# A change to a kernel

A Trainium2 kernel in raw Bass. Each change is traced through the code before it is run; then its result is given, and at the end why.

## The inputs

From the reference program:

~~~python
kernel_name = 'mk_decoder_postln_d1_seqx_r8_991e30'
~~~

The reference program's inputs, by name, type and shape:

~~~text
x: float32 [64, 128, 128]
ctx_768: float32 [64, 77, 96]
mask_BxS2_bf1: bool [64, 77]
L0_attn_W_qkv: float32 [128, 384]
L0_attn_b_qkv: float32 [384]
L0_attn_W_proj: float32 [128, 128]
L0_attn_b_proj: float32 [128]
L0_xattn_Wq: float32 [128, 128]
L0_xattn_Wk: float32 [96, 128]
L0_xattn_Wv: float32 [96, 128]
L0_xattn_Wo: float32 [128, 128]
L0_ffn_phi_w: float32 [2048, 128]
L0_ffn_phi_b: float32 [2048]
L0_ffn_expert_w: float32 [64, 128, 128]
L0_ffn_expert_b: float32 [64, 128]
~~~

## The kernel

This version passes the check below. Parts that the changes do not touch are left out, as marked.

~~~python
from contextlib import ExitStack
import numpy as np
import concourse.bass as bass
from concourse import mybir
ALU = mybir.AluOpType
ACT = mybir.ActivationFunctionType
X = mybir.AxisListType.X
F32 = mybir.dt.float32
F32R = mybir.dt.float32r
F16 = mybir.dt.float16
BF16 = mybir.dt.bfloat16
U8 = mybir.dt.uint8
B, S, D = 64, 128, 128
TOKENS = B * S
J, JP, CD = 77, 78, 96
# ... lines 16 to 32 left out
def reach(eng, sem, value):
    if not isinstance(value, int) or value > 0:
        eng.wait_ge(sem, value)
class Store:
    def __init__(self, nc, ctx, stage):
        self.nc, self.ctx, self.stage = nc, ctx, stage
    def sb(self, name, shape, dt=F32):
        return self.ctx.enter_context(self.nc.sbuf_tensor(f"{self.stage}_{name}", shape, dt))
    def ps(self, name, shape, dt=F32):
        return self.ctx.enter_context(self.nc.psum_tensor(f"{self.stage}_{name}", shape, dt))
    def sem(self, name):
        return self.ctx.enter_context(self.nc.semaphore(f"{self.stage}_{name}"))
def setup(nc, io, w):
    with ExitStack() as ctx:
        st = Store(nc, ctx, "setup")
# ... lines 48 to 56 left out
        loaded, cross_loaded, rep, folded, evac = (
            st.sem(n) for n in ("loaded", "cross_loaded", "rep", "folded", "evac"))
# ... lines 59 to 74 left out
        def _(dve):
# ... lines 76 to 80 left out
            for n, c in enumerate((0, 2)):
                dve.tensor_scalar(brep[:, n, :], ones[:], bqkv[:, c:c + 1], None, ALU.mult).then_inc(rep, 1)
# ... lines 83 to 97 left out
        def _(pe):
# ... lines 99 to 101 left out
            pe.matmul(pa[:, 128:256], wT[:, 2, :], wproj[:], start=True, stop=True)
            pe.matmul(pb[:, 0:1], wT[:, 1, :], bqkv[:, 0:1], start=True, stop=True)
            pe.matmul(pb[:, 1:2], wT[:, 0, :], bqkv[:, 1:2], start=True, stop=True)
# ... lines 105 to 110 stand in the diff
    x_in = io["x"].rearrange("(q b s) d -> q s b d", q=4, s=S)
    with ExitStack() as ctx:
        st = Store(nc, ctx, "attn")
        xTg = [st.sb(f"xTg{i}", [128, GB * 128]) for i in range(2)]
        uT = st.sb("uT", [128, 512])
        vp = [st.sb(f"vp{i}", [128, GB, 128]) for i in range(3)]
        rb = st.sb("rb", [128, GB])
        a = [st.sb(f"a{i}", [128, 512]) for i in range(2)]
        band = [st.sb(f"band{i}", [128, 512]) for i in range(6)]
        f2 = [st.sb(f"f2{i}", [128, 512]) for i in range(2)]
# ... lines 121 to 157 stand in the diff
                pool.dma_start(w.xres[:, q * 2048:(q + 1) * 2048].rearrange("s (b d) -> s b d", d=D), x_in[q])\
                    .then_inc(x_loaded[q], 16)
            pool.memset(w.xl[96:128].bitcast(F32), 0.0).then_inc(row_set, 1)
            pool.wait_ge(row_set, 1)
            for i in range(2):
                pool.tensor_copy(w.pack[i][:, :, 0:256], w.fill_row.unsqueeze(2).to_broadcast([128, 4, 256]))
                pool.memset(w.pack[i][:, :, 256:WIDE].bitcast(F32), 0.0).then_inc(w.pack_set, 1)
            for k in STEPS:
                for g in groups(k, 1):
                    pool.wait_ge(band_done, 2 * g + 2)
                    pool.tensor_tensor(band[4][:], band[1][:], band[2][:], ALU.add).then_inc(low_ready, 1)
# ... lines 169 to 180 stand in the diff
                reach(sync, s_made, g - 1)
                sync.dma_start(xTg[g % 2][:], io["xT"][:, residual(g)]).then_inc(xT_loaded[g % 2], 16)
                if g == 1:
                    sync.wait_ge(fill_made, 1)
                    sync.dma_start(w.fill_by_batch, w.fills[:]).then_inc(w.fill_stored, 16)
            for r in range(3):
# ... lines 187 to 197 stand in the diff
                    reach(pe, uT_ready, g)
                    pe.matmul(psU[:], w.m[:], xTg[g % 2][:], start=True, stop=True).then_inc(u_made, 1)
                    reach(pe, v_ready, g)
                    reach(pe, rb_ready, g)
                    for b in range(GB):
# ... lines 203 to 215 stand in the diff
                    for b in range(GB):
# ... lines 217 to 222 stand in the diff
                    for b in range(GB):
                        c = slice(b * 128, (b + 1) * 128)
                        ins = pe.matmul(psS[:, c], uT[:, c], xTg[g % 2][:, c], start=True, stop=True)
                    ins.then_inc(s_made, 1)
                for g in groups(k, 2):
                    pe.wait_ge(pT_ready, g + 1)
                    pe.wait_ge(v_ready, g + 1)
                    reach(pe, mv_ready, g - 1)
                    for b in range(GB):
# ... lines 232 to 264 stand in the diff
                    reach(act, f_ready, g - 1)
                    for b in range(GB):
# ... lines 267 to 272 stand in the diff
                    reach(act, mv_ready, g - 1)
                    for b in range(GB):
                        c = slice(b * 128, (b + 1) * 128)
# ... lines 276 to 285 stand in the diff
            dve.memset(w.fills[:, J:JP], -FILL)
            dve.tensor_scalar(w.fills[:, 0:J], w.mask[:], 1.0, FILL, ALU.subtract, ALU.mult).then_inc(fill_made, 1)
            for k in STEPS:
                for g in groups(k, 1):
                    dve.wait_ge(a_ready, g + 1)
                    reach(dve, mult_ready, g)
                    av = a[g % 2][:]
                    dve.tensor_scalar(band[0][:], av, T_095, 2.0, ALU.is_gt, ALU.add).then_inc(top_done, 1)
                    dve.tensor_scalar(band[1][:], av, T_025, -1.4, ALU.is_lt, ALU.mult)
                    dve.wait_ge(top_done, g + 1)
# ... lines 296 to 306 stand in the diff
                    dve.tensor_scalar(rb[:].rearrange("p (i b) -> p i b", i=2), V[:, :, :, 128], w.beta[:], SCALE,
                                      ALU.add, ALU.mult).then_inc(rb_ready, 1)
                    reach(dve, o_made, g - 2)
# ... lines 310 to 339 stand in the diff
                    for b in range(GB):
                        c = slice(b * 128, (b + 1) * 128)
                        ins = dve.tensor_tensor_reduce(out=f2[g % 2][:, c], in0=band[5][:, c], in1=av[:, c], scale=1.0,
                                                       scalar=-FILL, op0=ALU.mult, op1=ALU.max, accum_out=mx[:, b:b + 1])
                    ins.then_inc(mx_done, 1)
# ... lines 345 to 351 stand in the diff
    query, key = slice(0, 256), slice(256, 256 + 2 * JP)
    sync.dma_start(w.halves[r % 2].rearrange("h p c -> p h c"), w.qk[:].bitcast(F32)).then_inc(w.stored, 16)
    sync.wait_ge(w.stored, 16 * (r + 1))
    reach(sync, w.t_made, 2 * r - 2)
    own = w.pack[r % 2][:].bitcast(F32)
    fill = w.fill[r:r + 1].unsqueeze(1).to_broadcast([4, 4, 2 * JP])
    sync.dma_start(own[3:128:32, :, key], fill).then_inc(w.packed[r % 2], 16)
    high, low = (w.halves[r % 2, i].rearrange("(e q) c -> e q c", q=4) for i in range(2))
    for j, cols, src in ((0, slice(0, 256 + 2 * JP), high), (1, query, low), (1, key, high), (2, query, high),
                         (2, key, low)):
        sync.dma_start(own[j:128:4, :, cols], src[:, :, cols]).then_inc(w.packed[r % 2], 16)
def attend_context(nc, io, w):
    PAIRS = B // 2
    HW = 4 * JP
    WIDE = 256 + 2 * JP
    with ExitStack() as ctx:
        st = Store(nc, ctx, "cross")
        cg, c_loaded = w.cg, w.c_loaded
        qk, pack = w.qk, w.pack
        kd = [st.sb(f"kd{i}", [128, 4, 4, JP], F32R) for i in range(2)]
        vd = [st.sb(f"vd{i}", [128, 8, 96]) for i in range(3)]
        mx = [st.sb(f"mx{i}", [128, 128], F32R) for i in range(2)]
        pick = st.sb("pick", [128, 4, JP], F32R)
        mT = st.sb("mT", [128, 128], F32R)
        pT = [st.sb(f"pT{i}", [128, 4, 4, 128]) for i in range(2)]
# ... lines 377 to 381 left out
        stats = st.sb("stats", [128, 6])
        mv = [st.sb(f"mv{i}", [128, 2]) for i in range(2)]
        veps = st.sb("veps", [128, 1])
        rstd = [st.sb(f"rstd{i}", [128, 1]) for i in range(2)]
        psS = st.ps("S", [128, 2, 512])
# ... lines 387 to 389 left out
        psO = st.ps("O", [128, 4, 128])
        by_head = psO[:, 2:4, :].rearrange("t g (x k) -> t (g x) k", k=16)
        psM = st.ps("M", [128, 512])
        QUERY, KEY = slice(0, 256), slice(256, WIDE)
        stored, packed = w.stored, w.packed
        qk_made, high_ready, low_ready, t_made = w.qk_made, w.high_ready, w.low_ready, w.t_made
        kd_ready, v_made, vd_ready = (st.sem(n) for n in ("kd_ready", "v_made", "vd_ready"))
        s_made, mx_ready, m_made, mT_ready, e_low, e_ready, av_made, oS_ready, o_turned, rs_ready, on_ready, on_turned, \
            oT_ready = (
                st.sem(n) for n in ("s_made", "mx_ready", "m_made", "mT_ready", "e_low", "e_ready", "av_made", "oS_ready",
                                    "o_turned", "rs_ready", "on_ready", "on_turned", "oT_ready"))
        pj_made, y_done, st_done, mv_ready, ve_done, rstd_ready, x2_kept, xT_made, xh_ready, xl_ready = (
# ... lines 402 to 408 stand in the diff
        SHARED = B - 5
        def is_batch(n):
            return 0 <= n < B
        def x2_turned(n):
            return banks[:, 0, 0, :] if n < SHARED else psM[:, 0:128]
        def projected(n):
            return [(n + 4) // 2] if n % 2 == 0 and 0 <= n + 4 < B else []
        def valued(n):
            return [(n + 1) // 2] if n % 2 == 1 and 0 <= n + 1 < B else []
        def heads(t):
            return t.rearrange("j c (g a k) -> j (c g) a k", g=2, k=16)[:, :, 0:3:2, :]
        def tokens(n):
            return slice(n * 128, n * 128 + 128)
        @block.sync
        def _(sync):
# ... lines 424 to 429 stand in the diff
                if r == 4:
                    sync.dma_start(w.phi[:], io["phi"].rearrange("(c r) d -> r c d", r=128)).then_inc(w.phi_loaded, 16)
                    sync.dma_start(w.bias[:], io["phi_b"]).then_inc(w.phi_loaded, 16)
                sync.wait_ge(low_ready, r + 1)
                store_and_pack(sync, w, r)
        @block.tensor
        def _(pe):
            held = []
            def take_bank(reader, count):
                for sem, value in held:
                    pe.wait_ge(sem, value)
                held[:] = [(reader, count)]
            def queries_keys(r):
                take_bank(low_ready, r + 1)
                pe.wait_ge(c_loaded[r % 3], 16 * (r // 3 + 1))
                pe.matmul(psM[:, QUERY], w.xqs[:], w.x1T[:, r * 256:(r + 1) * 256], start=True, stop=True)
                pe.matmul(psM[:, KEY], w.xk[:], cg[r % 3][:], start=True, stop=True).then_inc(qk_made, 1)
            def own_values(r):
                take_bank(vd_ready, r + 1)
                for b in range(2):
                    ins = pe.matmul(psM[0:J, b * 128:(b + 1) * 128], cg[r % 3][:, b * JP:b * JP + J], w.xv[:],
                                    start=True, stop=True)
                ins.then_inc(v_made, 1)
            def turn_max(n):
                pe.wait_ge(mx_ready, 2 * n + 2)
                take_bank(mT_ready, n + 1)
                pe.matmul(psM[:, 0:128], mx[n % 2][:], w.neg_ident[:], start=True, stop=True).then_inc(m_made, 1)
            def project(n):
                pe.wait_ge(oT_ready, n + 1)
                take_bank(y_done, n + 1)
                pe.matmul(psM[:, 0:128], oT[n % 2][:], w.xo[:], start=True, stop=True).then_inc(pj_made, 1)
            def turn_x2(n):
# ... lines 462 to 466 left out
                pe.transpose(x2_turned(n), w.xres[:, tokens(n)], w.ident).then_inc(xT_made, 1)
            def scores(n, half):
# ... lines 469 to 477 left out
                ins.then_inc(s_made, 1)
# ... lines 479 to 487 left out
            def shift(n):
# ... lines 489 to 495 left out
            def values(n):
                pe.wait_ge(vd_ready, n // 2 + 1)
# ... lines 498 to 506 left out
                ins.then_inc(av_made, 1)
# ... lines 508 to 512 left out
            def turn_context(n):
                pe.wait_ge(on_ready, n + 1)
                pe.transpose(psO[:, 0, :], on[n % 2][:], w.ident).then_inc(on_turned, 1)
            def turn_weights(c):
                pe.wait_ge(diff_done, c + 1)
                pe.wait_ge(e_ready, B)
                for p in range(4 * c, 4 * c + 4):
# ... lines 520 to 531 stand in the diff
                    scores(n, 1)
                if is_batch(n - 3):
                    project(n - 3)
                if is_batch(n - 5):
# ... lines 536 to 546 stand in the diff
                    turn_context(n - 2)
                if n == B:
                    turn_weights(0)
                    turn_weights(1)
                if n == B + 1:
# ... lines 552 to 554 left out
        def _(act):
            def exponentials(n, half):
                if half == 0:
                    act.wait_ge(t_made, n + 1)
                    reach(act, av_made, n - 1)
                hs = slice(2 * half, 2 * half + 2)
                act.activation(pT[n % 2][0:J, hs, :, :], psP[:, hs, :, :], ACT.Exp)\
                    .then_inc(e_ready if half == 1 else e_low, 1)
            def weights_high(c):
# ... lines 564 to 569 stand in the diff
                if n == B + 1:
                    weights_high(0)
                    weights_high(1)
                if n == B + 2:
# ... lines 574 to 576 left out
                    exponentials(n - 1, 0)
                for r in projected(n):
# ... lines 579 to 590 stand in the diff
                    act.wait_ge(av_made, n - 1)
                    reach(act, o_turned, n - 2)
                    act.copy(oS[:], psO[:, 0:2, :]).then_inc(oS_ready, 1)
                if is_batch(n - 5):
                    act.wait_ge(xT_made, n - 4)
                    act.copy(w.xh[0:127, tokens(n - 5)], x2_turned(n - 5)[0:127]).then_inc(xh_ready, 1)
                if is_batch(n):
# ... lines 598 to 603 stand in the diff
                    act.copy(oT[n % 2][:], psO[:, 0, :]).then_inc(oT_ready, 1)
# ... lines 605 to 613 stand in the diff
                dve.memset(heads(vd[i][:])[:, :, :, 8], 1.0).then_inc(vd_clear, 1)
            def split_low(r):
                dve.wait_ge(high_ready, r + 1)
                dve.tensor_tensor(qk[:, 1, :], psM[:, 0:WIDE], qk[:, 0, :], ALU.subtract)\
                    .then_inc(low_ready, 1)
            def peak(n, half):
                dve.wait_ge(s_made, 2 * n + half + 1)
# ... lines 621 to 625 left out
            def add_residual(n):
                dve.wait_ge(pj_made, n + 1)
                reach(dve, x2_kept, n - 1)
                dve.tensor_tensor(y[n % 2][:], psM[:, 0:128], w.xres[:, tokens(n)], ALU.add).then_inc(y_done, 1)
            def aggregate(n):
                dve.wait_ge(y_done, n + 1)
                dve.bn_stats(stats[:], y[n % 2][:]).then_inc(st_done, 1)
                dve.wait_ge(st_done, n + 1)
                dve.memset(w.scratch[:], 0.0)
                dve.bn_aggr(mv[n % 2][:], stats[:]).then_inc(mv_ready, 1)
            def invert_sums(n):
                dve.wait_ge(o_turned, n + 1)
                reach(dve, on_ready, n)
                dve.reciprocal(rs[:], by_head[:, :, 8]).then_inc(rs_ready, 1)
# ... lines 640 to 643 left out
            def divide(n):
                dve.wait_ge(rs_ready, n + 1)
                reach(dve, on_turned, n - 1)
                dve.tensor_tensor(on[n % 2][:].rearrange("t (x e) -> t x e", e=8), by_head[:, :, 0:8],
                                  rs[:].unsqueeze(2).to_broadcast([128, 16, 8]), ALU.mult).then_inc(on_ready, 1)
            def differences(chunks):
                for c in chunks:
                    p = slice(4 * c, 4 * c + 4)
                    dve.tensor_tensor(w.diff[:, p, 0:127], w.phi[:, p, 0:127],
                                      w.phi[:, p, 127:128].to_broadcast([128, 4, 127]), ALU.subtract)\
                       .then_inc(diff_done, 1)
            def weights_low(c):
# ... lines 656 to 664 stand in the diff
                    aggregate(n - 4)
                if is_batch(n):
                    peak(n, 0)
                for r in projected(n):
# ... lines 669 to 674 stand in the diff
                    low_part(n - 5)
                if n == B + 2:
# ... lines 677 to 680 left out
                if n == B - 1:
                    dve.wait_ge(qk_made, PAIRS)
# ... lines 683 to 692 left out
        def _(pool):
            def clear_weights(i):
                pool.memset(pT[i][64:128], 0.0).then_inc(pT_set, 1)
                pool.wait_ge(pT_set, i + 1)
# ... lines 697 to 705 left out
            def normalise(n):
                pool.wait_ge(mv_ready, n + 1)
                pool.tensor_tensor(veps[:], mv[n % 2][:, 1:2], w.eps[:, 0:1], ALU.add).then_inc(ve_done, 1)
                pool.wait_ge(ve_done, n + 1)
                reach(pool, x2_kept, n - 1)
                pool.tensor_tensor(rstd[n % 2][:], veps[:], w.neg_half[:, 0:1], ALU.pow).then_inc(rstd_ready, 1)
                pool.wait_ge(rstd_ready, n + 1)
                pool.tensor_scalar(w.xres[:, tokens(n)], y[n % 2][:], mv[n % 2][:, 0:1], rstd[n % 2][:],
                                   ALU.subtract, ALU.mult).then_inc(x2_kept, 1)
# ... lines 715 to 720 stand in the diff
                if is_batch(n - 4):
                    normalise(n - 4)
def gather_slots(nc, io, w, psX):
    TILES = TOKENS // 128
    UNITS = 2 * TILES
    KEEPS = 3
    with ExitStack() as ctx:
        st = Store(nc, ctx, "gather")
        mx = [st.sb(f"mx{i}", [128, 2, 16], F32R) for i in range(2)]
        e = [st.sb(f"e{i}", [128, 2, 16, 32]) for i in range(2)]
        rsum = [st.sb(f"rsum{i}", [128, 32]) for i in range(2)]
        rinv = [st.sb(f"rinv{i}", [128, 32]) for i in range(2)]
# ... lines 733 to 739 left out
        x2h_ready, x2l_ready = st.sem("x2h_ready"), st.sem("x2l_ready")
        (l_made, low_max, mx_ready, kept, shifted, e_ready, sum_done, rinv_ready, d_ready, d_read, dh_ready, dl_ready,
         x_made) = (
            st.sem(n) for n in ("l_made", "low_max", "mx_ready", "kept", "shifted", "e_ready", "sum_done", "rinv_ready",
                                "d_ready", "d_read", "dh_ready", "dl_ready", "x_made"))
        stored = [st.sem(f"stored{i}") for i in range(KEEPS)]
# ... lines 746 to 752 left out
        def _(sync):
            sync.dma_start(w.we[:], io["expert_w"].rearrange("n d h -> d n h")).then_inc(w.we_loaded, 16)
            sync.dma_start(w.beT[:], io["expert_bT"]).then_inc(w.be_loaded, 16)
            for u in range(UNITS):
                sync.wait_ge(kept, 2 * u + 2)
                sync.dma_start(w.kept[rows(u), u % 2], keep[u % KEEPS][:]).then_inc(stored[u % KEEPS], 16)
            for i in range(KEEPS):
                sync.wait_ge(stored[i], 16 * len(range(i, UNITS, KEEPS)))
# ... lines 761 to 856 left out
def run_experts(nc, w, psX, mix):
    with ExitStack() as ctx:
        st = Store(nc, ctx, "expert")
        xt = st.sb("xt", [128, 4, 512])
        stats = st.sb("stats", [128, 16, 6])
        mv = st.sb("mv", [128, 16, 2])
        veps = st.sb("veps", [128, 16])
        rstd = st.sb("rstd", [128, 16])
# ... lines 865 to 869 left out
        psT = st.ps("T", [128, 16, 128])
# ... lines 871 to 879 left out
        def _(dve):
# ... lines 881 to 892 left out
            def normalise(c):
                dve.wait_ge(rstd_ready, c + 1)
                dve.wait_ge(w2_ready, 2)
                for k in PARTS[c]:
                    ins = dve.tensor_scalar(n[:, k, :], psT[:, k, :], mv[:, k, 0:1], rstd[:, k:k + 1],
                                            ALU.subtract, ALU.mult)
                ins.then_inc(n_ready, 1)
# ... lines 900 to 998 left out
class Mix:
# ... lines 1000 to 1003 left out
    def __init__(self, nc, ctx, w, psX):
        st = Store(nc, ctx, "mix")
        self.w = w
        self.read = [st.sb(f"read{i}", [128, 2, 16, 32]) for i in range(self.READS)]
        self.high = [st.sb(f"high{i}", [128, 16]) for i in range(2)]
        self.less = [st.sb(f"less{i}", [128, 2, 16, 32]) for i in range(2)]
        self.mx = [st.sb(f"mx{i}", [128, 16], F32R) for i in range(2)]
        self.e = [st.sb(f"e{i}", [128, 16, EXPERTS]) for i in range(2)]
        self.sums = [st.sb(f"sums{i}", [128, 16]) for i in range(2)]
        self.rinv = [st.sb(f"rinv{i}", [128, 16]) for i in range(2)]
        self.cc = [st.sb(f"c{i}", [128, 16, EXPERTS]) for i in range(2)]
        self.psL = [psX[:, 0:2, :], psX[:, 2:4, :]]
        (self.l_made, self.mx_ready, self.shifted, self.lowered, self.high_ready, self.less_ready, self.e_ready,
         self.sum_done, self.rinv_ready, self.c_ready, self.cT_made) = (
            st.sem(n) for n in ("l_made", "mx_ready", "shifted", "lowered", "high_ready", "less_ready", "e_ready",
                                "sum_done", "rinv_ready", "c_ready", "cT_made"))
        self.loaded = [st.sem(f"loaded{i}") for i in range(self.READS)]
# ... lines 1021 to 1032 left out
    def shift(self, pe, t):
# ... lines 1034 to 1048 left out
    def peaks(self, dve, t):
        mx = self.mx[t % 2]
# ... lines 1051 to 1081 left out
def mix_slots(nc, w, mix, out):
    TILES, UNITS, READS, EARLY = mix.TILES, mix.UNITS, mix.READS, mix.EARLY
    with ExitStack() as ctx:
        st = Store(nc, ctx, "last")
        cT = [st.sb(f"cT{i}", [128, 8, 128]) for i in range(2)]
        y = [st.sb(f"y{i}", [128, 128]) for i in range(2)]
        stats = st.sb("stats", [128, 6])
        mv = [st.sb(f"mv{i}", [128, 2]) for i in range(2)]
        veps = st.sb("veps", [128, 1])
        rstd = [st.sb(f"rstd{i}", [128, 1]) for i in range(2)]
        shift = [st.sb(f"shift{i}", [128, 1]) for i in range(2)]
        res = [st.sb(f"res{i}", [128, 2, 128]) for i in range(2)]
        psT = st.ps("T", [128, 8, 128])
# ... lines 1095 to 1097 left out
        y_done, st_done, mv_ready, ve_done, rstd_ready, shift_ready, res_ready = (
            st.sem(n) for n in ("y_done", "st_done", "mv_ready", "ve_done", "rstd_ready", "shift_ready", "res_ready"))
        stored = [st.sem("stored0"), st.sem("stored1")]
# ... lines 1101 to 1143 left out
        def _(act):
            for k in ORDER:
# ... lines 1146 to 1153 left out
                for t in tiles(k, 8):
# ... lines 1155 to 1157 left out
                    act.activation(res[t // 2 % 2][:, t % 2, :], y[t % 2][:], ACT.Identity, bias=shift[t % 2][:],
                                   scale=rstd[t % 2][:]).then_inc(res_ready, 1)
# ... lines 1160 to 1182 left out
        def _(pool):
            for k in ORDER:
# ... lines 1185 to 1191 left out
                for t in tiles(k, 7):
                    pool.wait_ge(mv_ready, t + 1)
                    pool.tensor_tensor(veps[:], mv[t % 2][:, 1:2], w.eps[:, 0:1], ALU.add).then_inc(ve_done, 1)
                    pool.wait_ge(ve_done, t + 1)
                    reach(pool, res_ready, t - 1)
                    pool.tensor_tensor(rstd[t % 2][:], veps[:], w.neg_half[:, 0:1], ALU.pow).then_inc(rstd_ready, 1)
                    pool.wait_ge(rstd_ready, t + 1)
                    pool.tensor_scalar(shift[t % 2][:], mv[t % 2][:, 0:1], -1.0, rstd[t % 2][:], ALU.mult, ALU.mult)\
                        .then_inc(shift_ready, 1)
class Weights:
    pass
def decoder_block(nc, io, out):
    with ExitStack() as ctx:
        st = Store(nc, ctx, "kept")
        w = Weights()
        x1T_space = ExitStack()
        w.xres = st.sb("xres", [128, TOKENS])
# ... lines 1209 to 1211 left out
        w.ident = w.consts[:, C_IDENT:C_ROW]
        w.fill_row = w.consts[:, C_ROW:C_SEL]
        w.sel = w.consts[:, C_SEL:C_OWN]
# ... lines 1215 to 1217 left out
        w.neg_half = st.sb("neg_half", [128, 16])
        w.eps = st.sb("eps", [128, 16])
        w.scratch = st.sb("scratch", [128, 1])
        w.c_loaded = [st.sem(f"c_loaded{i}") for i in range(3)]
        w.mask_loaded, w.fill_stored = st.sem("mask_loaded"), st.sem("fill_stored")
        w.phi_loaded, w.we_loaded, w.be_loaded = (st.sem(n) for n in ("phi_loaded", "we_loaded", "be_loaded"))
        w.phi = st.sb("phi", [128, 16, 128])
        w.bias = st.sb("bias", [128, 16])
        with ExitStack() as first:
            sf = Store(nc, first, "first")
            w.x1T = x1T_space.enter_context(nc.sbuf_tensor("first_x1T", [128, TOKENS], F32, side="right"))
# ... lines 1229 to 1232 left out
            w.xk, w.xv = sf.sb("xk", [CD, 128]), sf.sb("xv", [CD, 128])
            w.mask, w.fills = sf.sb("mask", [B, J], U8), sf.sb("fills", [B, JP])
            fill = nc.dram_tensor("kept_fill", (B, JP), F32, kind="Internal").ap()
            w.fill_by_batch, w.fill = fill, fill.rearrange("(r b) t -> r (b t)", b=2)
            wide = 256 + 2 * JP
            w.qk = sf.sb("qk", [128, 2, wide], F32R)
            w.pack = [sf.sb(f"pack{i}", [128, 4, wide], F32R) for i in range(2)]
            w.halves = nc.dram_tensor("first_halves", (2, 2, 128, wide), F32, kind="Internal").ap()
# ... lines 1241 to 1246 stand in the diff
            over = lambda name, shape: ctx.enter_context(nc.sbuf_tensor(f"over_{name}", shape, F32R, side="right"))
            w.w2h, w.w2l = over("w2h", [128, EXPERTS * MADE]), over("w2l", [128, EXPERTS * MADE])
# ... lines 1249 to 1251 left out
            with nc.sbuf_tensor("over_diff", [128, 16, 128], F32, side="right") as w.diff:
# ... lines 1253 to 1255 left out
        with ExitStack() as banks:
            sl = Store(nc, banks, "slots")
            psX = sl.ps("X", [128, 4, 512])
# ... lines 1259 to 1294 left out
~~~

## The check

Each version is built for the chip and then run in the instruction-level simulator with its race detector on. The run must end, and the outputs must be finite and agree with the reference within bounds. A version can fail by a data race, a semaphore race, a deadlock, NaN or inf, wrong values, a read of memory that it has not written, or a refusal by the build. The simulator fills memory that was never written with NaN and refuses most reads of bytes that still belong to an earlier tile.

## Change 1, to the kernel above

~~~diff
--- before.py
+++ after.py
@@ -105,6 +105,76 @@
             pe.matmul(pb[:, 2:3], brep[:, 0, :], bqkv[:, 1:2], start=True, stop=True)
             pe.matmul(pb[:, 128:256], brep[:, 1, :], wproj[:], start=True, stop=False)
             pe.matmul(pb[:, 128:256], ones[0:1, :], bproj[:], start=False, stop=True).then_inc(folded, 1)
+class FirstNorm:
+    GB = 4
+    LAST = B // GB - 1
+    def __init__(self, sf, w):
+        GB = self.GB
+        self.w = w
+        self.sums = [sf.sb(f"sums{i}", [128, GB]) for i in range(2)]
+        self.rinv = sf.sb("rinv", [128, GB])
+        self.y = [sf.sb(f"y{i}", [128, GB, 128]) for i in range(2)]
+        self.stats = sf.sb("stats", [128, GB, 6])
+        self.mv = [sf.sb(f"mv{i}", [128, GB, 2]) for i in range(2)]
+        self.veps = sf.sb("veps", [128, GB])
+        self.rstd = [sf.sb(f"rstd{i}", [128, GB]) for i in range(2)]
+        self.shift = [sf.sb(f"shift{i}", [128, GB]) for i in range(2)]
+        (self.p_ready, self.o_made, self.y_chain, self.mv_ready, self.pool_chain, self.rstd_ready, self.shift_ready,
+         self.x1_ready, self.x1T_made, self.x1T_kept) = (
+            sf.sem(n) for n in ("p_ready", "o_made", "y_chain", "mv_ready", "pool_chain", "rstd_ready", "shift_ready",
+                                "x1_ready", "x1T_made", "x1T_kept"))
+    def tokens(self, g):
+        return slice(g * 512, (g + 1) * 512)
+    def add_residual(self, dve, g, psO):
+        w, y, mv = self.w, self.y[g % 2], self.mv[g % 2]
+        dve.wait_ge(self.p_ready, g + 1)
+        reach(dve, self.mv_ready, g)
+        dve.reciprocal(self.rinv[:], self.sums[g % 2][:]).then_inc(self.y_chain, 1)
+        dve.wait_ge(self.o_made, g + 1)
+        dve.wait_ge(self.y_chain, 3 * g + 1)
+        reach(dve, self.x1_ready, g - 1)
+        for b in range(self.GB):
+            c = slice(b * 128, (b + 1) * 128)
+            ins = dve.scalar_tensor_tensor(out=y[:, b, :], in0=psO[:, c], scalar=self.rinv[:, b:b + 1],
+                                           in1=w.xres[:, self.tokens(g)][:, c], op0=ALU.mult, op1=ALU.add)
+        ins.then_inc(self.y_chain, 1)
+        dve.wait_ge(self.y_chain, 3 * g + 2)
+        for b in range(self.GB):
+            ins = dve.bn_stats(self.stats[:, b, :], y[:, b, :])
+        ins.then_inc(self.y_chain, 1)
+        dve.wait_ge(self.y_chain, 3 * g + 3)
+        dve.memset(w.scratch[:], 0.0)
+        for b in range(self.GB):
+            ins = dve.bn_aggr(mv[:, b, :], self.stats[:, b, :])
+        ins.then_inc(self.mv_ready, 1)
+    def invert_spread(self, pool, g):
+        w = self.w
+        pool.wait_ge(self.mv_ready, g + 1)
+        pool.tensor_tensor(self.veps[:], self.mv[g % 2][:, :, 1], w.eps[:, 0:self.GB], ALU.add).then_inc(self.pool_chain, 1)
+        pool.wait_ge(self.pool_chain, g + 1)
+        reach(pool, self.x1_ready, g - 1)
+        pool.tensor_tensor(self.rstd[g % 2][:], self.veps[:], w.neg_half[:, 0:self.GB], ALU.pow).then_inc(self.rstd_ready, 1)
+    def find_shift(self, dve, g):
+        dve.wait_ge(self.rstd_ready, g + 1)
+        reach(dve, self.x1_ready, g - 1)
+        dve.scalar_tensor_tensor(out=self.shift[g % 2][:], in0=self.mv[g % 2][:, :, 0], scalar=-1.0,
+                                 in1=self.rstd[g % 2][:], op0=ALU.mult, op1=ALU.mult).then_inc(self.shift_ready, 1)
+    def normalise(self, act, g):
+        act.wait_ge(self.shift_ready, g + 1)
+        for b in range(self.GB):
+            ins = act.activation(self.w.xres[:, self.tokens(g)][:, b * 128:(b + 1) * 128], self.y[g % 2][:, b, :],
+                                 ACT.Identity, bias=self.shift[g % 2][:, b:b + 1], scale=self.rstd[g % 2][:, b:b + 1])
+        ins.then_inc(self.x1_ready, 1)
+    def turn(self, pe, g, bank):
+        pe.wait_ge(self.x1_ready, g + 1)
+        reach(pe, self.x1T_kept, g)
+        for b in range(self.GB):
+            c = slice(b * 128, (b + 1) * 128)
+            ins = pe.transpose(bank[:, c], self.w.xres[:, self.tokens(g)][:, c], self.w.ident)
+        ins.then_inc(self.x1T_made, 1)
+    def keep_turned(self, act, g, bank):
+        act.wait_ge(self.x1T_made, g + 1)
+        act.copy(self.w.x1T[:, self.tokens(g)], bank).then_inc(self.x1T_kept, 1)
 def attention(nc, io, w):
     GB = 4
     GROUPS = B // GB
@@ -121,37 +191,34 @@
         mx = st.sb("mx", [128, GB])
         nb = [st.sb(f"nb{i}", [128, GB]) for i in range(2)]
         pr = [st.sb(f"pr{i}", [128, 512]) for i in range(2)]
-        sums = [st.sb(f"sums{i}", [128, GB]) for i in range(2)]
         pT = [st.sb(f"pT{i}", [128, 512]) for i in range(2)]
-        rinv = st.sb("rinv", [128, GB])
-        y = [st.sb(f"y{i}", [128, GB, 128]) for i in range(2)]
-        stats = st.sb("stats", [128, GB, 6])
-        mv = [st.sb(f"mv{i}", [128, GB, 2]) for i in range(2)]
-        veps = st.sb("veps", [128, GB])
-        rstd = [st.sb(f"rstd{i}", [128, GB]) for i in range(2)]
-        shift = [st.sb(f"shift{i}", [128, GB]) for i in range(2)]
+        norm, LAST = w.norm, w.norm.LAST
+        sums, p_ready, o_made, mv_ready, x1_ready, x1T_kept = (
+            norm.sums, norm.p_ready, norm.o_made, norm.mv_ready, norm.x1_ready, norm.x1T_kept)
+        psV = st.ps("V", [128, 2, 512])
         psU, psS, psT, psX = (st.ps(n, [128, 512]) for n in ("U", "S", "T", "X"))
-        psO = [st.ps(f"O{i}", [128, 512]) for i in range(2)]
-        psV = st.ps("V", [128, 2, 512])
+        last_O, other_O = st.ps("O1", [128, 512]), st.ps("O0", [128, 512])
+        psO = [other_O, last_O]
+        w.last_O = last_O[:]
         V = psV[:, :, 0:258].rearrange("p i (b e) -> p i b e", b=2)
         xT_loaded = [st.sem("xT_loaded0"), st.sem("xT_loaded1")]
         x_loaded = [st.sem(f"x_loaded{q}") for q in range(4)]
-        (u_made, v_made, s_made, uT_ready, v_ready, rb_ready, a_ready, f_ready, p_ready, pT_made, pT_ready,
-         o_made, mv_ready, rstd_ready, shift_ready, x1_ready, x1T_made, x1T_kept, low_ready, mult_ready, band_done, top_done,
-         mx_done, y_chain, pool_chain) = (
+        (u_made, v_made, s_made, uT_ready, v_ready, rb_ready, a_ready, f_ready, pT_made, pT_ready, low_ready, mult_ready,
+         band_done, top_done, mx_done) = (
             st.sem(n) for n in ("u_made", "v_made", "s_made", "uT_ready", "v_ready", "rb_ready", "a_ready",
-                                "f_ready", "p_ready", "pT_made", "pT_ready", "o_made", "mv_ready",
-                                "rstd_ready", "shift_ready", "x1_ready", "x1T_made", "x1T_kept", "low_ready",
-                                "mult_ready", "band_done", "top_done", "mx_done", "y_chain", "pool_chain"))
+                                "f_ready", "pT_made", "pT_ready", "low_ready", "mult_ready", "band_done", "top_done",
+                                "mx_done"))
         fill_made, row_set = st.sem("fill_made"), st.sem("row_set")
         WIDE = 256 + 2 * JP
-        FIRST = range(2)
+        PAIRS = range(2)
         block = ctx.enter_context(nc.Block())
         def residual(g):
             return slice(g * 512, (g + 1) * 512)
         def groups(k, lag):
             return [k - lag] if 0 <= k - lag < GROUPS else []
-        STEPS = range(GROUPS + 5)
+        def but_last(k, lag, left):
+            return [k - lag] if 0 <= k - lag < GROUPS - left else []
+        STEPS = range(GROUPS + 3)
         @block.gpsimd
         def _(pool):
             for q in range(4):
@@ -169,12 +236,8 @@
                     pool.wait_ge(low_ready, g + 1)
                     reach(pool, f_ready, g)
                     pool.tensor_tensor(band[5][:], band[4][:], band[3][:], ALU.add).then_inc(mult_ready, 1)
-                for g in groups(k, 3):
-                    pool.wait_ge(mv_ready, g + 1)
-                    pool.tensor_tensor(veps[:], mv[g % 2][:, :, 1], w.eps[:, 0:GB], ALU.add).then_inc(pool_chain, 1)
-                    pool.wait_ge(pool_chain, g + 1)
-                    reach(pool, x1_ready, g - 1)
-                    pool.tensor_tensor(rstd[g % 2][:], veps[:], w.neg_half[:, 0:GB], ALU.pow).then_inc(rstd_ready, 1)
+                for g in but_last(k, 3, 1):
+                    norm.invert_spread(pool, g)
         @block.sync
         def _(sync):
             for g in range(GROUPS):
@@ -187,11 +250,17 @@
                 sync.dma_start(w.cg[r][:], io["ctxT"][:, r * 2 * JP:(r + 1) * 2 * JP]).then_inc(w.c_loaded[r], 16)
             sync.wait_ge(w.pack_set, 2)
             sync.wait_ge(w.fill_stored, 16)
-            for r in FIRST:
-                sync.wait_ge(w.low_ready, r + 1)
-                store_and_pack(sync, w, r)
+            sync.wait_ge(w.low_ready, 1)
+            store_and_pack(sync, w, 0)
         @block.tensor
         def _(pe):
+            def queries_keys(r):
+                pe.wait_ge(x1T_kept, 1)
+                pe.wait_ge(uT_ready, GROUPS)
+                reach(pe, w.low_ready, r)
+                pe.wait_ge(w.c_loaded[r], 16)
+                pe.matmul(psU[:, 0:256], w.xqs[:], w.x1T[:, r * 256:(r + 1) * 256], start=True, stop=True)
+                pe.matmul(psU[:, 256:WIDE], w.xk[:], w.cg[r][:], start=True, stop=True).then_inc(w.qk_made, 1)
             for k in STEPS:
                 for g in groups(k, 0):
                     pe.wait_ge(xT_loaded[g % 2], 16 * (g // 2 + 1))
@@ -203,13 +272,8 @@
                         ins = pe.matmul(V[:, b // 2, b % 2, :], xTg[g % 2][:, b * 128:(b + 1) * 128], w.w2a[:],
                                         start=True, stop=True, skip_group_check=True)
                     ins.then_inc(v_made, 1)
-                for r in [k - GROUPS] if k - GROUPS in FIRST else []:
-                    pe.wait_ge(x1T_kept, 1)
-                    pe.wait_ge(uT_ready, GROUPS)
-                    reach(pe, w.low_ready, r)
-                    pe.wait_ge(w.c_loaded[r], 16)
-                    pe.matmul(psU[:, 0:256], w.xqs[:], w.x1T[:, r * 256:(r + 1) * 256], start=True, stop=True)
-                    pe.matmul(psU[:, 256:WIDE], w.xk[:], w.cg[r][:], start=True, stop=True).then_inc(w.qk_made, 1)
+                if k == GROUPS:
+                    queries_keys(0)
                 for g in groups(k, 2):
                     pe.wait_ge(p_ready, g + 1)
                     reach(pe, pT_ready, g)
@@ -217,6 +281,8 @@
                         c = slice(b * 128, (b + 1) * 128)
                         ins = pe.transpose(psT[:, c], pr[g % 2][:, c], w.ident)
                     ins.then_inc(pT_made, 1)
+                if k == GROUPS + 1:
+                    queries_keys(1)
                 for g in groups(k, 0):
                     pe.wait_ge(uT_ready, g + 1)
                     reach(pe, a_ready, g)
@@ -232,33 +298,32 @@
                         c = slice(b * 128, (b + 1) * 128)
                         ins = pe.matmul(psO[g % 2][:, c], pT[g % 2][:, c], vp[g % 3][:, b, :], start=True, stop=True)
                     ins.then_inc(o_made, 1)
-                for g in groups(k, 4):
-                    pe.wait_ge(x1_ready, g + 1)
-                    reach(pe, x1T_kept, g)
-                    for b in range(GB):
-                        c = slice(b * 128, (b + 1) * 128)
-                        ins = pe.transpose(psX[:, c], w.xres[:, residual(g)][:, c], w.ident)
-                    ins.then_inc(x1T_made, 1)
+                for g in but_last(k, 4, 2):
+                    norm.turn(pe, g, psX)
         @block.scalar
         def _(act):
+            def keep_weights(k):
+                for g in groups(k, 2):
+                    act.wait_ge(pT_made, g + 1)
+                    reach(act, o_made, g - 1)
+                    act.copy(pT[g % 2][:], psT[:]).then_inc(pT_ready, 1)
+            def high_part(r):
+                act.wait_ge(w.qk_made, r + 1)
+                reach(act, w.stored, 16 * r)
+                act.copy(w.qk[:, 0, :], psU[:, 0:WIDE]).then_inc(w.high_ready, 1)
             for k in STEPS:
                 for g in groups(k, 0):
                     act.wait_ge(u_made, g + 1)
                     reach(act, s_made, g)
                     act.activation(uT[:], psU[:], ACT.Identity, bias=w.cvec[:]).then_inc(uT_ready, 1)
-                for g in groups(k, 4):
-                    act.wait_ge(shift_ready, g + 1)
-                    for b in range(GB):
-                        ins = act.activation(w.xres[:, residual(g)][:, b * 128:(b + 1) * 128], y[g % 2][:, b, :],
-                                             ACT.Identity, bias=shift[g % 2][:, b:b + 1], scale=rstd[g % 2][:, b:b + 1])
-                    ins.then_inc(x1_ready, 1)
-                for g in groups(k, 2):
-                    act.wait_ge(pT_made, g + 1)
-                    reach(act, o_made, g - 1)
-                    act.copy(pT[g % 2][:], psT[:]).then_inc(pT_ready, 1)
-                for g in groups(k, 5):
-                    act.wait_ge(x1T_made, g + 1)
-                    act.copy(w.x1T[:, residual(g)], psX[:]).then_inc(x1T_kept, 1)
+                if k >= GROUPS:
+                    keep_weights(k)
+                for g in but_last(k, 4, 2):
+                    norm.normalise(act, g)
+                if k < GROUPS:
+                    keep_weights(k)
+                for g in but_last(k, 5, 2):
+                    norm.keep_turned(act, g, psX[:])
                 for g in groups(k, 0):
                     act.wait_ge(rb_ready, g + 1)
                     act.wait_ge(s_made, g + 1)
@@ -267,6 +332,8 @@
                         c = slice(b * 128, (b + 1) * 128)
                         ins = act.activation(a[g % 2][:, c], psS[:, c], ACT.Identity, bias=rb[:, b:b + 1], scale=SCALE)
                     ins.then_inc(a_ready, 1)
+                if k == GROUPS:
+                    high_part(0)
                 for g in groups(k, 1):
                     act.wait_ge(f_ready, g + 1)
                     reach(act, pT_made, g - 1)
@@ -276,10 +343,8 @@
                         ins = act.activation(pr[g % 2][:, c], f2[g % 2][:, c], ACT.Exp, bias=nb[g % 2][:, b:b + 1],
                                              scale=0.5, accum_out=sums[g % 2][:, b:b + 1])
                     ins.then_inc(p_ready, 1)
-                for r in [k - GROUPS] if k - GROUPS in FIRST else []:
-                    act.wait_ge(w.qk_made, r + 1)
-                    reach(act, w.stored, 16 * r)
-                    act.copy(w.qk[:, 0, :], psU[:, 0:WIDE]).then_inc(w.high_ready, 1)
+                if k == GROUPS + 1:
+                    high_part(1)
         @block.vector
         def _(dve):
             dve.wait_ge(w.mask_loaded, 16)
@@ -296,11 +361,8 @@
                     dve.scalar_tensor_tensor(out=band[3][:], in0=av, scalar=T_085, in1=band[0][:],
                                              op0=ALU.is_gt, op1=ALU.add).then_inc(band_done, 1)
                     dve.tensor_scalar(band[2][:], av, T_01, -0.4, ALU.is_lt, ALU.mult).then_inc(band_done, 1)
-                for g in groups(k, 4):
-                    dve.wait_ge(rstd_ready, g + 1)
-                    reach(dve, x1_ready, g - 1)
-                    dve.scalar_tensor_tensor(out=shift[g % 2][:], in0=mv[g % 2][:, :, 0], scalar=-1.0,
-                                             in1=rstd[g % 2][:], op0=ALU.mult, op1=ALU.mult).then_inc(shift_ready, 1)
+                for g in but_last(k, 4, 1):
+                    norm.find_shift(dve, g)
                 for g in groups(k, 0):
                     dve.wait_ge(v_made, g + 1)
                     reach(dve, a_ready, g)
@@ -310,30 +372,11 @@
                     dve.tensor_tensor(vp[g % 3][:].rearrange("p (i b) e -> p i b e", i=2), V[:, :, :, 0:128],
                                       w.b2[:].unsqueeze(1).unsqueeze(1).to_broadcast([128, 2, 2, 128]), ALU.add)\
                        .then_inc(v_ready, 1)
-                for g in groups(k, 3):
+                for g in but_last(k, 3, 1):
                     if g == 0:
                         for q in range(4):
                             dve.wait_ge(x_loaded[q], 16)
-                    dve.wait_ge(p_ready, g + 1)
-                    reach(dve, mv_ready, g)
-                    dve.reciprocal(rinv[:], sums[g % 2][:]).then_inc(y_chain, 1)
-                    dve.wait_ge(o_made, g + 1)
-                    dve.wait_ge(y_chain, 3 * g + 1)
-                    reach(dve, x1_ready, g - 1)
-                    for b in range(GB):
-                        c = slice(b * 128, (b + 1) * 128)
-                        ins = dve.scalar_tensor_tensor(out=y[g % 2][:, b, :], in0=psO[g % 2][:, c], scalar=rinv[:, b:b + 1],
-                                                       in1=w.xres[:, residual(g)][:, c], op0=ALU.mult, op1=ALU.add)
-                    ins.then_inc(y_chain, 1)
-                    dve.wait_ge(y_chain, 3 * g + 2)
-                    for b in range(GB):
-                        ins = dve.bn_stats(stats[:, b, :], y[g % 2][:, b, :])
-                    ins.then_inc(y_chain, 1)
-                    dve.wait_ge(y_chain, 3 * g + 3)
-                    dve.memset(w.scratch[:], 0.0)
-                    for b in range(GB):
-                        ins = dve.bn_aggr(mv[g % 2][:, b, :], stats[:, b, :])
-                    ins.then_inc(mv_ready, 1)
+                    norm.add_residual(dve, g, psO[g % 2])
                 for g in groups(k, 1):
                     dve.wait_ge(mult_ready, g + 1)
                     reach(dve, p_ready, g - 1)
@@ -345,7 +388,7 @@
                 for g in groups(k, 1):
                     dve.wait_ge(mx_done, g + 1)
                     dve.tensor_scalar(nb[g % 2][:], mx[:], -0.5, None, ALU.mult).then_inc(f_ready, 1)
-                for r in [k - GROUPS] if k - GROUPS in FIRST else []:
+                for r in [k - GROUPS] if k - GROUPS in PAIRS else []:
                     dve.wait_ge(w.high_ready, r + 1)
                     dve.tensor_tensor(w.qk[:, 1, :], psU[:, 0:WIDE], w.qk[:, 0, :], ALU.subtract).then_inc(w.low_ready, 1)
 def store_and_pack(sync, w, r):
@@ -402,7 +445,10 @@
             st.sem(n) for n in ("pj_made", "y_done", "st_done", "mv_ready", "ve_done", "rstd_ready",
                                 "x2_kept", "xT_made", "xh_ready", "xl_ready"))
         diff_done, w_made, wh_done = (st.sem(n) for n in ("diff_done", "w_made", "wh_done"))
-        consts_set, vd_zero, vd_clear, pT_set = (st.sem(n) for n in ("consts_set", "vd_zero", "vd_clear", "pT_set"))
+        mx_set, pick_set, vd_zero, vd_clear, pT_set = (
+            st.sem(n) for n in ("mx_set", "pick_set", "vd_zero", "vd_clear", "pT_set"))
+        norm, LAST = w.norm, w.norm.LAST
+        all_O = psO[:].rearrange("t g c -> t (g c)")
         block = ctx.enter_context(nc.Block())
         PACKS = 6 * 16
         STEPS = range(-1, B + 5)
@@ -424,6 +470,8 @@
             def load_context(r):
                 sync.wait_ge(v_made, r - 2)
                 sync.dma_start(cg[r % 3][:], io["ctxT"][:, r * 2 * JP:(r + 1) * 2 * JP]).then_inc(c_loaded[r % 3], 16)
+            sync.wait_ge(low_ready, 2)
+            store_and_pack(sync, w, 1)
             for r in range(2, PAIRS):
                 if r + 1 < PAIRS:
                     load_context(r + 1)
@@ -520,12 +568,18 @@
                     ins = pe.transpose(psW[:, p * 128:(p + 1) * 128], w.diff[:, p, :], w.ident)
                 ins.then_inc(w_made, 1)
             for n in STEPS:
-                for r in projected(n):
-                    queries_keys(r)
-                for r in valued(n):
-                    own_values(r)
+                if n > 0:
+                    for r in projected(n):
+                        queries_keys(r)
+                    for r in valued(n):
+                        own_values(r)
                 if is_batch(n):
                     scores(n, 0)
+                if n == 0:
+                    norm.turn(pe, LAST - 1, all_O)
+                    queries_keys(2)
+                if n == 2:
+                    pe.wait_ge(norm.x1T_kept, LAST + 1)
                 if is_batch(n - 2):
                     values(n - 2)
                 if is_batch(n):
@@ -536,11 +590,14 @@
                     turn_x2(n - 5)
                 if is_batch(n - 2):
                     turn_products(n - 2)
+                if n == 1:
+                    norm.turn(pe, LAST, all_O)
                 if is_batch(n):
                     turn_max(n)
                     turned_scores(n)
                 if n == 0:
-                    pe.wait_ge(consts_set, 1)
+                    own_values(0)
+                    pe.wait_ge(pick_set, 1)
                 if is_batch(n):
                     shift(n)
                 if is_batch(n - 2):
@@ -564,6 +621,13 @@
                 b = slice(c * 512, (c + 1) * 512)
                 act.wait_ge(w_made, c + 1)
                 act.copy(w.w1h[:, b], psW[:, b]).then_inc(wh_done, 1)
+            def keep_values(r):
+                act.wait_ge(v_made, r + 1)
+                act.wait_ge(vd_clear, min(r, 2) + 1)
+                reach(act, av_made, 2 * r - 4)
+                act.copy(heads(vd[r % 3][0:J])[:, :, :, 0:8],
+                         psM[0:J, 0:256].rearrange("j (x i e) -> j x i e", i=2, e=8)).then_inc(vd_ready, 1)
+            norm.normalise(act, LAST - 1)
             for n in STEPS:
                 if n in (1, 2):
                     act.wait_ge(pT_set, n)
@@ -579,12 +643,11 @@
                     act.wait_ge(qk_made, r + 1)
                     reach(act, stored, 16 * r)
                     act.copy(qk[:, 0, :], psM[:, 0:WIDE]).then_inc(high_ready, 1)
-                for r in valued(n):
-                    act.wait_ge(v_made, r + 1)
-                    act.wait_ge(vd_clear, min(r, 2) + 1)
-                    reach(act, av_made, 2 * r - 4)
-                    act.copy(heads(vd[r % 3][0:J])[:, :, :, 0:8],
-                             psM[0:J, 0:256].rearrange("j (x i e) -> j x i e", i=2, e=8)).then_inc(vd_ready, 1)
+                if n == 0:
+                    norm.keep_turned(act, LAST - 1, all_O)
+                if n > 0:
+                    for r in valued(n):
+                        keep_values(r)
                 if is_batch(n - 1):
                     exponentials(n - 1, 1)
                 if is_batch(n - 2):
@@ -598,6 +661,11 @@
                     act.wait_ge(m_made, n + 1)
                     reach(act, t_made, n)
                     act.copy(mT[:], psM[:, 0:128]).then_inc(mT_ready, 1)
+                if n == 0:
+                    keep_values(0)
+                    norm.normalise(act, LAST)
+                if n == 1:
+                    norm.keep_turned(act, LAST, all_O)
                 if is_batch(n - 2):
                     act.wait_ge(on_turned, n - 1)
                     reach(act, pj_made, n - 3)
@@ -605,9 +673,7 @@
         @block.vector
         def _(dve):
             for i in range(2):
-                dve.memset(mx[i][:].bitcast(F32), 0.0)
-            dve.tensor_copy(pick[:], w.sel.unsqueeze(2).to_broadcast([128, 4, JP])).then_inc(consts_set, 1)
-            dve.wait_ge(consts_set, 1)
+                dve.memset(mx[i][:].bitcast(F32), 0.0).then_inc(mx_set, 1)
             def clear_values(i):
                 dve.memset(vd[i][:], 0.0).then_inc(vd_zero, 1)
                 dve.wait_ge(vd_zero, i + 1)
@@ -656,9 +722,14 @@
                 b = slice(c * 512, (c + 1) * 512)
                 dve.wait_ge(wh_done, c + 1)
                 dve.tensor_tensor(w.w1l[:, b], psW[:, b], w.w1h[:, b], ALU.subtract)
+            norm.add_residual(dve, LAST, w.last_O)
+            clear_values(0)
+            dve.wait_ge(mx_set, 2)
             for n in STEPS:
-                if n < 2:
-                    clear_values(n + 1)
+                if n == 1:
+                    clear_values(2)
+                if n == 3:
+                    dve.wait_ge(norm.x1_ready, LAST + 1)
                 if n == B + 3:
                     weights_low(2)
                 if is_batch(n - 4):
@@ -669,6 +740,10 @@
                     split_low(r)
                 if is_batch(n):
                     peak(n, 1)
+                if n == 0:
+                    dve.tensor_copy(pick[:], w.sel.unsqueeze(2).to_broadcast([128, 4, JP])).then_inc(pick_set, 1)
+                    norm.find_shift(dve, LAST)
+                    clear_values(1)
                 if is_batch(n - 3):
                     add_residual(n - 3)
                 if is_batch(n - 5):
@@ -715,6 +790,8 @@
             for n in STEPS:
                 if is_batch(n + 1):
                     own_keys(n + 1)
+                if n == -1:
+                    norm.invert_spread(pool, LAST)
                 if n < 1:
                     pool.wait_ge(kd_ready, 2 * n + 4)
                     clear_weights(n + 1)
@@ -1241,6 +1318,7 @@
             w.qk_made, w.high_ready, w.low_ready, w.stored, w.pack_set, w.t_made = (
                 sf.sem(n) for n in ("qk_made", "high_ready", "low_ready", "stored", "pack_set", "t_made"))
             w.packed = [sf.sem("packed0"), sf.sem("packed1")]
+            w.norm = FirstNorm(sf, w)
             setup(nc, io, w)
             attention(nc, io, w)
             x1T_space.close()
~~~

### Trace

1. The diff by hunk.
- `FirstNorm` is new. It holds sums, rinv, y, stats, mv, veps, rstd, shift and ten semaphores, all in the `first` scope, with LAST = 64/4-1 = 15.
- `attention` allocates V first, then U, S, T, X, O1, O0, and exports `w.last_O`. STEPS shrinks to range(19).
- Pool, PE, ACT and DVE in `attention` stop early through `but_last`. `store_and_pack(1)` leaves.
- `attend_context` gains `all_O`, `mx_set` and `pick_set`. It takes over group 14 normalise/turn/keep and all of group 15's norm.
- Sync in that stage packs pair 1. Within n = 0 `queries_keys(2)` moves behind `scores(0, 0)`; `own_values(0)` moves to n = 0, as does pick.
- `w.norm` is made before `setup`.

2. Trip counts in `attention`. `add_residual` with `but_last(k, 3, 1)` runs g = 0..14 (last k = 17), so `mv_ready` ends at 15 and `y_chain` at 45. `find_shift` runs g = 0..14 (last k = 18), so `shift_ready` is 15. `normalise` and `turn` run g = 0..13 (last k = 17) and `keep_turned` g = 0..13 (k = 18), so `x1_ready` and `x1T_kept` are 14. The softmax and PV matmuls of g = 15 finish at k = 17, so `p_ready` and `o_made` are 16. Nothing is cut off by range(19).

3. Does the tail of `attention` deadlock? At k = 16 PE does `queries_keys(0)`, then the transposes of g = 14. ACT does `keep_weights`, normalise 12, keep 11, then `high_part(0)`, then exp of 15. DVE gives f_ready 16 before waiting on high_ready 1. At k = 17 PE transposes 15 (p_ready 16), then `queries_keys(1)` waits low_ready 1. ACT's `high_part(1)` waits stored 16, which sync gives after low_ready 1. `turn(13)` waits x1_ready 14, which ACT gives after `keep_weights`. All of these are met.

4. Group 15 values in the next stage. `add_residual(15)` waits p_ready 16, mv_ready 15, o_made 16, y_chain 46 (45 plus its reciprocal) and x1_ready 14: all reachable. `sums[1]` was written by exp of g = 15 and lives in `first`. y[1] was last read by normalise 13, covered by x1_ready 14. Pool's `invert_spread(15)` waits mv_ready 16 and pool_chain 16. `find_shift(15)` waits rstd_ready 16. `normalise(15)` waits shift_ready 16. The counts close.

5. Where does `last_O` live? The order V(2), U, S, T, X, O1, O0 puts O1 in the seventh bank. The next stage has S(2), left-out lines, `psO` (one bank) and `psM` (one bank). `psP` has shape slices [.., 4, 4, JP-or-128]. With four banks for it, `psO` is the seventh bank, the same as O1, and `psM` is O0's. The left-out allocation lines would confirm four. The new allocation order only makes sense with that layout, since scores or values would otherwise land on it. So `last_O` and `all_O` are the same bank.

6. Who writes `psO` first in that stage? At n = 0 PE runs `scores(0, 0)`, then `norm.turn(pe, LAST - 1, all_O)`. `turn(14)` waits `x1_ready` >= 15 and `x1T_kept` >= 14. The latter was met before the stage began. The 15th x1_ready comes from `norm.normalise(act, LAST - 1)`, the first thing ACT does, whose only wait is `shift_ready` 15, already met in `attention`.

7. Who reads that bank at the same time? DVE, after two memsets of `mx`, runs `norm.add_residual(dve, LAST, w.last_O)`, whose four `scalar_tensor_tensor` read `psO[:, c]`. They report through y_chain 47, and later mv_ready 16. Does PE wait on either before `turn(14)`? The printed waits in `turn` name neither. ACT does not wait on DVE work of this stage before x1_ready 15. Pool runs `own_keys(0)` before `invert_spread(pool, LAST)`, so its mv_ready 16 wait comes after the kd work PE needs for batch 0.

8. Could `scores(0, 0)` carry the order? Its body is left out. What it needs at n = 0 is kd from Pool and qk packs from DMA. DVE's products of this stage at that time are mx zeros, vd zeros and group 15's norm, none of them an operand of the first scores. PE's first printed waits on new DVE results are mx_ready and low_ready 3 in `turn_max(0)`, and `pick_set`, all after `turn(14)`. So no visible path runs from the last read of `last_O` to the transposes that overwrite it.

9. Consequence. The Trainium skill's PSUM page says a TensorE write and a VectorE read in one bank and quadrant at once is a collision, and the engines run independently. In time, DVE usually finishes first, since PE waits on kd and on four ACTIVATEs, but that is no ordering.

10. The remaining uses of the bank. `keep_turned(14)` reads at ACT n = 0. `turn(15)` at n = 1 waits x1T_kept 15. `values(0)` at n = 2 sits behind `pe.wait_ge(norm.x1T_kept, LAST + 1)`. These close.

11. psM at n = 0: `queries_keys(2)` has nothing held. `turn_max(0)` then waits low_ready 3, and `own_values(0)` waits mT_ready 1. ACT's mT copy precedes `keep_values(0)`, which waits v_made 1 and vd_clear 1. `own_values(1)` waits vd_ready 1. No cycle.

12. Sync: `store_and_pack(1)` needs low_ready 2, already met, and stored 32. ACT's r = 2 copy into qk waits stored 32. `load_context(3)` waits v_made 1, given at PE n = 0, before `queries_keys(3)` at n = 2. This closes.

13. vd and pick: `clear_values(1)` at n = 0 serves `keep_values(1)` at n = 1, and `clear_values(2)` at n = 1 serves r = 2 at n = 3. pick is written before `pick_set`, and `shift(0)` is behind it. The extra SBUF is about 4.5 KiB kept through the stage, and the total cannot be formed from the printed lines.

14. Weighing: counts, values and deadlock paths close. The open access is `turn(14)` into `all_O` against `add_residual(15)` reading `last_O`, with no wait between PE and DVE in the printed lines. A detector that goes by ordering should report it. An unseen wait in `scores`, or a check by timing only, would let it through. The forecast is a data race on that bank.

Verdict before the run: it fails with a data race (chance of passing: 36 in 100).

### Result

The version failed with a data race.

~~~text
PsumBankConflict: PSUM bank conflict (core 0): PE WRITE(cross_O) and the earlier DVE READ(attn_O1) both use PSUM bank 6, partitions 0-31, and nothing orders them: the earlier instruction is DVE instruction #490 and engine PE is only synchronized with DVE instructions through #483.
Prior Instruction I-8734 : DVE TensorScalarPtr out=[dt.float32@first_y1_set+384:[[512, 128], [1, 128]]] in=[dt.float32@attn_O1_set+384:[[512, 128], [1, 128]], dt.float32@first_rinv_set+3:[[4, 128], [1, 1]], dt.float32@kept_xres_set+8064:[[8192, 128], [1, 128]]] op0=AluOpType.mult reverse0=False op1=AluOpType.add reverse1=False apply_transpose=False is_tensor_scalar_addr=False is_scalar_tensor_tensor=True is_tensor_tensor_scan=False negate_second_output=False  update:S[first_y_chain]++1
Current Instruction I-2359 :  PE Matmult wait:S[first_x1T_kept]>=14 out=[dt.float32@cross_O_set:[[512, 128], [1, 128]]] in=[dt.float32@kept_consts_set:[[137, 128], [1, 128]], dt.float32@kept_xres_set+7168:[[8192, 128], [1, 128]]] start_tensor_calc=True stop_tensor_calc=True is_transpose=True tile_size=(128, 128) tile_position=(0, 0) 
~~~

## Trying a fix

Steps 6 to 8 found it. The message's DVE read of attn_O1 is the b = 3 product of add_residual(15); its PE write to cross_O is b = 0 of turn(14), which waits only x1T_kept >= 14 there. The repair must make PE wait for y_chain 47.

~~~diff
--- before.py
+++ after.py
@@ -577,4 +577,5 @@
                     scores(n, 0)
                 if n == 0:
+                    pe.wait_ge(norm.y_chain, 3 * LAST + 2)
                     norm.turn(pe, LAST - 1, all_O)
                     queries_keys(2)
~~~

The count 3 * 15 + 2 = 47 is reached by the last of the four reads of last_O. The 48th increment follows DVE's own wait for 47, so it brings no semaphore race. DVE reaches 47 from counts met in attention, so no cycle arises. turn(15) and values(0) stand behind this wait on PE. The main risk is a second fault in the moved vd, x1T or psM work, or in left-out lines, which the first fault hid. Chance of passing: 85 in 100.

The patched version failed with a data race.

~~~text
RaceCondition: Serialization hazard (Pool instruction with Q7 core 4 writing SBUF partitions 64-79 then Pool instruction with Q7 core 0 writing SBUF partitions 64-79): the earlier instruction is Pool instruction #81 and engine Pool is only synchronized with Pool instructions through #80 when the current instruction issues; two Q7 cores both reading, or both writing, the same 16 SBUF partitions at the same time can corrupt data and hang the Pool engine (seen on trn2 hardware). Make the Pool engine wait for the earlier instruction's completion before it issues the current one.
Earlier instruction:
I-10183 :  PL TensorTensor wait:S[first_x1_ready]>=14 out=[dt.float32@first_rstd1_set:[[4, 128], [1, 4]]] in=[dt.float32@first_veps_set:[[4, 128], [1, 4]], dt.float32@kept_neg_half_set:[[16, 128], [1, 4]]] op=AluOpType.pow  update:S[first_rstd_ready]++1
Current instruction:
[cut]
~~~

### A second try, on top of the first

The bank conflict is gone; a second fault that it hid now shows. The earlier instruction, Pool #81, is the pow of invert_spread(15): all 128 partitions from 0, so core 4 writes 64-79. The current one is cut; it is likely the memset of pT[0][64:128] in clear_weights(0), whose operand starts at 64, so core 0 writes 64-79. Change 1 put norm.invert_spread(pool, LAST) at n == -1 right before it. The wait between them, kd_ready >= 2, says nothing of the pow, and the pool_chain wait covers only the add, which fits "through #80". Pool must wait for rstd_ready 16 after the pow. The wait belongs at this call, since the calls in attention have no such memset behind them. Moving the call behind clear_weights would rest on that helper's own wait for pT_set.

~~~diff
--- before.py
+++ after.py
@@ -794,4 +794,5 @@
                 if n == -1:
                     norm.invert_spread(pool, LAST)
+                    pool.wait_ge(norm.rstd_ready, LAST + 1)
                 if n < 1:
                     pool.wait_ge(kd_ready, 2 * n + 4)
~~~

Groups 0 to 14 gave 15 increments of rstd_ready and this pow gives the sixteenth, so the wait is met by Pool's own preceding instruction and cannot deadlock. It puts the pow before the memset on all eight cores. The add before it was not reported against own_keys(0). The remaining risk is a later fault not yet reached, in the moved clears, pick, x1T or a left-out line. Chance of passing: 84 in 100.

The patched version passed the check.

The run confirms both waits together; the patched version was not run on a chip. The first wait was run alone and met the second message; the second wait was not run without the first. The patch cures both faults and leaves the moved work where change 1 put it. "waits only x1T_kept >= 14 there" is false: `turn(14)` first waits `x1_ready` 15, which is not ordered after any group 15 read. The current instruction of the second message is cut, so that it is the memset in `clear_weights(0)` is inferred from the printed order of the Pool code. The helper's own wait for pT_set was not relied on.

## Why change 1 failed

The first rule is that of the message and of the Trainium skill's PSUM page: TensorE and VectorE must be ordered per bank and quadrant. In the passing kernel group 14 was turned into `psX`, a tensor separate from `psO`, and the O reads ended inside `attention`. A chip could be harmed when the accesses overlap (status 1004, wrong reads), or if the transpose lands first and the residual reads overwritten data. How often this happens was not measured.

The second rule is in the second message: two Q7 cores must not both write, or both read, the same 16 partitions at once. The skill's GPSIMD page adds that one Pool instruction does not hold back the next. Core numbers count from the operand's start partition, so a full-height tile and one that starts at 64 give partitions 64-79 to different cores. Before the change every such `pow` ended inside `attention`, and `clear_weights(0)` followed only `own_keys(0)` and its `kd_ready` wait.

The trace in hindsight. The forecast was right, with the right pair and cause, and steps 6 to 8 decided it. The recount holds: `y_chain` ends at 45 in `attention`, and the reads of group 15 bring it to 47; `x1_ready` and `x1T_kept` stand at 14.

Step 5 inferred the bank from left-out allocation lines, and the message settles it as bank 6. Step 8 rested on the left-out body of `scores`, and "only synchronized with DVE instructions through #483" settles that it carries no such order. Step 13's "about 4.5 KiB" recounts to 4384 bytes per partition of `FirstNorm` tiles from their shapes, which is about 4.3 KiB.

The trace named no second fault. Step 7 placed `invert_spread(pool, LAST)` behind `own_keys(0)`, but no step looked at the Pool instruction that follows it. The patched version needed a wait there too.

To carry over. When work moves across a stage boundary, list each late read of an old stage's PSUM tensor and check that the first write to the new tensor in that bank is ordered after that very read, by a wait on its semaphore or through other waits; a count raised by an earlier group of the same chain is not enough. On Pool, also compare the start partitions of the moved instruction and its new neighbours. Where they differ so that different cores both write, or both read, the same 16 partitions, and no wait or explicit drain orders the two yet, add one.
